# Cross-window attention and a routed mixture-of-experts layer with shared expert

A Trainium2 kernel in raw Bass, and a series of changes to it. Each change is traced through the code, then its result is given.

The kernel normalises 2048 tokens, computes windowed attention in two branches over two batches, and sends each token to 6 of 16 experts beside a shared expert that sees every token. Routing on the vector queue turns expert counts into rows of `xs_dram`; the gpsimd queue scatters 96 blocks of token rows there, and SP loads the 128-row tiles into a ring of seven `xg` slots. The tensor engine writes projections, gate, up and down products into PSUM banks, which the scalar and vector engines read out, and SP stores the results to `y_dram` through four `y_s` slots. The gpsimd queue then gathers those rows into seven places, and `add_results` sums them into `yacc`. All queues run independently and are ordered by explicit semaphore counts such as `sent`, `mid_ok`, `put`, `got`, `qkv_ps` and `qkv_ok`.

## The inputs

The reference program's inputs, by name, type and shape:

~~~text
L0_attn_x: float32 [2, 1024, 256]
L0_attn_qkv_w: float32 [16, 48]
L0_attn_conv_w0: float32 [8, 1, 3, 3]
L0_attn_conv_b0: float32 [8]
L0_attn_conv_w1: float32 [8, 1, 3, 3]
L0_attn_conv_b1: float32 [8]
L0_attn_proj_w: float32 [16, 16]
L0_attn_proj_b: float32 [16]
L0_attn_ln_w: float32 [16]
L0_attn_ln_b: float32 [16]
L0_ffn_gate_weight: float32 [16, 256]
L0_ffn_e_score_correction_bias: float32 [16]
L0_ffn_gate_proj: float32 [16, 176, 256]
L0_ffn_up_proj: float32 [16, 176, 256]
L0_ffn_down_proj: float32 [16, 256, 176]
L0_ffn_shared_gate_w: float32 [352, 256]
L0_ffn_shared_up_w: float32 [352, 256]
L0_ffn_shared_down_w: float32 [256, 352]
~~~

## The kernel

This version passes the check below. Parts that the changes do not touch are left out, as marked.

~~~python
from contextlib import ExitStack
import concourse.bass as bass
from concourse import mybir
F32 = mybir.dt.float32
F32R = mybir.dt.float32r
I32 = mybir.dt.int32
ALU = mybir.AluOpType
ACT = mybir.ActivationFunctionType
AX = mybir.AxisListType
P = 128
B = 2
ROWS = 1024
H = 256
KT = H // P
T = B * ROWS
C = 16
TOK = H // C
WIN = 8
HD = C // 2
NE = 16
TOP = 6
I = 176
HALF = I // 2
SI = 2 * I
NBLK = 4
BT = T // NBLK
TILES = BT // P
SHARED = -(-SI // P)
UNITS = SHARED * NBLK
UP = 2 * KT * P
WTILE = UP + H
LN_EPS = 1e-5
COMBO = 3 * HD * P
NT = T * TOP // P + NE - 1
RT = NT + 1
KEEP = 8
REC = KT * 2 * I + 2 * H
XW = H + NE
RING = 7
LEAD = 4
LANES = 6
FLIGHT_AHEAD, FLIGHT = 2, 3
PACED = 40
YRING = 4
WINDOW_OPS = (41, 41, 41, 41)
AHEAD = 11
SENT_BY = 32
MARKS = (5, 9, 12, 14, 15, 16)
PARTS = 7
READY = {0: MARKS[0] * TOP, MARKS[0] * TOP - NE + 1: MARKS[1] * TOP, MARKS[1] * TOP - NE + 1: TOK * TOP}
DONE = {first: min(mark * TOP + NE - 1, NT) for first, mark in zip((0,) + MARKS[1:], MARKS[1:])}
C_QKV, C_PROJ, C_GATE = 0, 3 * C, 4 * C
C_ROW = C_GATE + KT * NE
R_BIAS, R_LNW, R_LNB, R_PB, R_CW, R_CB = 0, NE, NE + C, NE + 2 * C, NE + 3 * C, NE + 3 * C + 6 * HD
CONSTS = C_ROW + R_CB + 1
WARM_UP, KEEP_WARM = 22, 10
VISITS = C // 2
SHARED_NORMS = range(4, VISITS)
LTS = 4
ROWS_AT = 6
QKV_JOBS = B * WIN * 2
EARLY_JOBS = QKV_JOBS // 2
FIRST_JOBS = 6
LO_POOL = 2
SILS = 3
ROUTE_PLAN = {-1: 23, 0: 1, 1: 18, 2: 14, 3: 12, 4: 12}
HEADS_PLAN = {7: 1, 8: 2, 9: 2, 10: 1, 11: 1}
TAIL = NE - 2
XCHUNKS = ((0, 4), (4, 10), (10, 16))
OUT_CHUNKS = ((0, 4), (4, 8), (8, 12), (12, 15), (15, 16))
ATTX_AT = {40: ((0, 0),), 41: ((0, 1),), 42: ((0, 2),), 43: ((0, 3),), 44: ((1, 0),), 45: ((1, 1),), 46: ((1, 2),), 47: ((1, 3),),
           65: ((2, 0),), 66: ((2, 1),), 67: ((2, 2),), 68: ((2, 3),), 84: ((3, 0), (3, 1)), 85: ((3, 2), (3, 3))}
TRANSPOSES_AT = {50: (0,), 51: (1,), 52: (2,), 53: (3,), 54: (4,), 55: (5,), 56: (6,), 57: (7,),
                 87: (8, 9), 88: (10, 11), 89: (12, 13), 90: (14, 15)}
XN_AT = 87
XN_OUT_AT = 32
FULL = T * TOP // P
PADS_AT = 2
PROJECTIONS_AT = {91 + j: (j,) for j in range(8)}
PROJECTION_WEIGHTS_AT = range(85, 89)
NORM_AT = 100
GROUPS = ((0, 3), (3, 6), (6, 9), (9, 12), (12, 14), (14, 15), (15, 16))
WIDE = 3
FETCHES = tuple((first, last, k) for first, last in GROUPS for k in range(TOP))
FEW, PLACES = 4, 7
ADD_AT = {}
for _n in range(24):
    ADD_AT.setdefault(76 + 14 * _n // 9, []).append(_n)
def place_of(n):
    return n % FEW if n < 2 * FEW else n % PLACES
def before_at(n):
    return next((m for m in range(n - 1, -1, -1) if place_of(m) == place_of(n)), None)
def fetched(n):
    return sum(last - first for first, last, _ in (FETCHES[m] for m in range(n + 1) if place_of(m) == place_of(n)))
def quota_until(t):
    return min(sum(WINDOW_OPS) - AHEAD, 7 * min(t, SENT_BY) // 4 + (19 * max(t - SENT_BY, 0) + 9) // 10)
def attention_quota(t):
    return quota_until(t + 1) - quota_until(t)
def late_jobs(s):
    if s not in range(5):
        return (), (), ()
    n = FIRST_JOBS + 2 * s
    return (n,), (), (n + 1,)
def on_vector(n):
    return n >= EARLY_JOBS and n % 4 == 3
def job(n):
    if n < EARLY_JOBS:
        return 0, n // 2, n % 2
    return 1, n % WIN, (n - EARLY_JOBS) // WIN
class Tally:
    def __init__(self):
        self.n = 0
    def add(self, k=1):
        self.n += k
    def value(self):
        return self.n
def build(nc, x, wall, wexp, consts, out):
    ctx = ExitStack()
    with ctx:
# ... lines 120 to 128 left out
        def sem(name):
            return ctx.enter_context(nc.semaphore(name))
        xn_dram = nc.dram_tensor("xn_dram", [T, H], F32).ap()
        xs_dram = nc.dram_tensor("xs_dram", [(NT + 1) * P, XW], F32).ap()
        y_dram = nc.dram_tensor("y_dram", [NT * P, H], F32).ap()
# ... lines 134 to 206 left out
        guA = [ctx.enter_context(nc.psum_tensor(f"gate{i}", [P, BT], F32)) for i in range(2)]
        guB = [ctx.enter_context(nc.psum_tensor(f"up{i}", [P, BT], F32)) for i in range(2)]
        ps_y = ctx.enter_context(nc.psum_tensor("ps_y", [P, TILES * H], F32))
        misc = [ctx.enter_context(nc.psum_tensor(f"misc{i}", [P, 512], F32)) for i in range(2)]
# ... lines 211 to 243 left out
        Z = qkv[:, 4096:8192]
        xn2 = qkv[:, 8192:12288]
        SC, VAL, PAIR, GS, GR, BEAT, EIGHT, SUM, ONE, TWO = 0, 256, 512, 896, 960, 1024, 1280, 1408, 1536, 1792
        MORE, SAME, COUNT = 512, 768, 1024
        prodf = prod[:, :, :].rearrange("p a b -> p (a b)")
        def area(a, n):
            return prodf[:, a:a + n]
        def ce(a):
            return area(a, 256).rearrange("p (c e) -> p c e", e=NE)
        def lane_runs():
            return [(slice(32 * a + b, 32 * a + 32, 2), b, slice(a, 64, 4)) for a in range(4) for b in range(B)]
        def by_lane(table, b, r):
            return table[ROWS * b:ROWS * (b + 1), :].rearrange("(c r) w -> r c w", c=C)[r]
        places = [gat[:, i, :] for i in range(FEW - 1)] + [spare[:, :], sc[:, 0:WIDE * H]] + [prod[:, i, H:H + WIDE * H] for i in range(2)]
        def bank(n):
            return (misc[1][:, :], ps_y[:, 0:2 * H], ps_y[:, 2 * H:4 * H])[n % 3]
        def normed(engine, n):
            both = sum(m in SHARED_NORMS for m in range(n + 1))
            engine.wait_ge(xn_ok, 2 * (n + 1) - both)
            if n in SHARED_NORMS:
                engine.wait_ge(xn_odd, both)
        def lt_bank(n):
            return (guA[0], guA[1], guB[0], guB[1])[n % LTS][0:2 * NE, 0:2 * P]
        def job_bank(n):
            if FIRST_JOBS <= n < EARLY_JOBS:
                return misc[1][:, :]
            if n < FIRST_JOBS:
                return (misc[1][:, :], ps_y[:, 0:2 * H], ps_y[:, 2 * H:4 * H])[n % 3]
            return (misc[1][:, :], misc[0][:, :], ps_y[:, 0:2 * H], ps_y[:, 2 * H:4 * H])[n % 4]
        def qkv_home(bt, i, jh, br):
            c0 = (bt * 2 + br) * COMBO
            home = qkv[:, c0:c0 + COMBO].rearrange("p (t d k) -> p t d k", t=3, d=HD)
            if br == 0:
                return home[:, :, :, i * 16 + jh * 8:i * 16 + jh * 8 + 8]
            return home.rearrange("p t d (j i) -> p i t d j", i=WIN)[:, i, :, :, jh * 8:jh * 8 + 8]
        def rounds(t, later):
            return t + later + 3
        def landed(engine, lanes, n):
            for i, lane in enumerate(lanes):
                if len(range(i, n, LANES)):
                    engine.wait_ge(lane, 16 * len(range(i, n, LANES)))
        def zero_tiles(engine, t0, t1, done):
            engine.dma_start(xs_dram[t0 * P:t1 * P, :].rearrange("(t p) w -> p t w", p=P),
                             zrow[:, :].unsqueeze(1).to_broadcast([P, t1 - t0, XW])).then_inc(done, 16)
        def zero_pads(engine, queue, quads):
            engine.wait_ge(pads_ok, 1)
            engine.wait_ge(tail_zeros, 16)
            regs = [engine.alloc_register(f"pad_at{quads[0]}_{i}") for i in range(4)]
            for e in quads:
                queue.load(regs, pad_row[0:1, e:e + 4])
                for reg in regs:
                    row0 = queue.snap(reg, min_val=0, max_val=NT * P)
                    engine.dma_start(xs_dram[bass.ds(row0, P), :], zrow[:, :]).then_inc(pad_zeros, 16)
        def zeros_left(engine):
            engine.wait_ge(tail_zeros, 16)
            engine.wait_ge(pad_zeros, 16 * NE)
        def load_x(engine, n, b_of):
            c0, c1 = XCHUNKS[n]
            for run, b, r in lane_runs():
                if b == b_of:
                    engine.dma_start(yacc[run, c0 * H:c1 * H].rearrange("p (c w) -> p c w", w=H),
                                     x[b].rearrange("(c r) w -> r c w", c=C)[r, c0:c1, :]).then_inc(x_in[n], 16)
        def store_out(engine, i, b, done):
            c0, c1 = OUT_CHUNKS[i]
            engine.wait_ge(norm_ok, (c1 - 1) // TILES + 1)
            engine.wait_ge(added, TOP * sum(first < c1 for first, _ in GROUPS))
            for run, b_of, r in lane_runs():
                if b_of == b:
                    engine.dma_start(out[b].rearrange("(c r) w -> r c w", c=C)[r, c0:c1, :],
                                     yacc[run, c0 * H:c1 * H].rearrange("p (c w) -> p c w", w=H)).then_inc(done, 16)
        block = ctx.enter_context(nc.Block())
        @block.sync
        def _(sp):
            for n in range(len(XCHUNKS)):
                load_x(sp, n, 0)
                if n == 1:
                    sp.dma_start(cst[:, :], consts).then_inc(cst_in, 16)
            for m in range(SHARED):
                sp.dma_start(raw[:, m, :], wall[m]).then_inc(raw_in[m], 16)
            sp.wait_ge(zeros, 1)
            zero_tiles(sp, FULL, NT + 1, tail_zeros)
            for e in range(TAIL):
                sp.dma_start(wrec[:, e * REC:(e + 1) * REC], wexp[:, e * REC:(e + 1) * REC]).then_inc(w_in, 16)
            zero_pads(sp, nc.sync, range(0, NE // 2, 4))
            sp.wait_ge(d_ok, UNITS)
            sp.wait_ge(erow_ps, 1)
            sp.wait_ge(rows_ok, 2)
            sp.wait_ge(weights_ok, 1)
            sp.wait_ge(m_ok, UNITS)
            sp.dma_start(wrec[:, TAIL * REC:], wexp[:, TAIL * REC:]).then_inc(tail_in, 16)
            sp.wait_ge(qkv_ps, QKV_JOBS - WIN)
            def load_tile(t):
                if t in READY:
                    landed(sp, sent, READY[t])
                if t >= RING:
                    sp.wait_ge(mid_ok, t - RING + 1)
                sp.dma_start(xg[:, t % RING, :], xs_dram[t * P:(t + 1) * P, :]).then_inc(xg_in[t % RING], 16)
            def store_tile(t):
                sp.wait_ge(y_sb, t + 1)
                sp.dma_start(y_dram[t * P:(t + 1) * P, :], y_s[:, t % YRING, :]).then_inc(put[t % YRING], 16)
            for t in range(LEAD):
                load_tile(t)
            for t in range(NT + 3):
                if t + LEAD < NT:
                    load_tile(t + LEAD)
                if t >= 3:
                    store_tile(t - 3)
                if t - XN_OUT_AT in range(2 * 4):
                    run, b, r = lane_runs()[t - XN_OUT_AT]
                    sp.dma_start(by_lane(xn_dram, b, r), xw[run, :, 0:H]).then_inc(xn_out, 16)
                if XN_AT <= t < XN_AT + 2 * 4:
                    sp.wait_ge(attx_ok, 16)
                    sp.wait_ge(xn_out, 16 * 8)
                    run, b, r = lane_runs()[t - XN_AT]
                    sp.dma_start(xn2[run, :], xn_dram[ROWS * b:ROWS * (b + 1), :].rearrange("(k m) w -> k (m w)", m=TOK)[r]
                                 ).then_inc(xn_in, 16)
            for i in range(len(OUT_CHUNKS)):
                store_out(sp, i, 0, out_sp)
            sp.wait_ge(out_sp, 16 * 4 * len(OUT_CHUNKS))
            for i in range(YRING):
                sp.wait_ge(put[i], 16 * len(range(i, NT, YRING)))
        @block.gpsimd
        def _(pool):
            nc.gpsimd.memset(ident[:, :], 0.0).then_inc(gen, 1)
            nc.gpsimd.memset(mask8[:, :], 1.0).then_inc(gen, 1)
            nc.gpsimd.memset(expo[:, :], -0.5).then_inc(gen, 1)
            nc.gpsimd.memset(zrow[:, :], 0.0).then_inc(zeros, 1)
            pool.wait_ge(gen, 3)
            nc.gpsimd.affine_select(out=ident[:, :], in_=ident[:, :], compare_op=ALU.not_equal, fill=1.0, base=0,
                                    pattern=[[-1, P]], channel_multiplier=1).then_inc(masks, 1)
            nc.gpsimd.affine_select(out=mask8[:, :], in_=mask8[:, :], compare_op=ALU.is_ge, fill=0.0, base=0,
                                    pattern=[[-C, WIN]], channel_multiplier=1).then_inc(gen, 1)
            pool.wait_ge(gen, 4)
            nc.gpsimd.affine_select(out=mask8[:, :], in_=mask8[:, :], compare_op=ALU.is_ge, fill=0.0, base=C - 1,
                                    pattern=[[C, WIN]], channel_multiplier=-1).then_inc(masks, 1)
            def power(q):
                c0, c1 = XCHUNKS[q]
                pool.wait_ge(stat, q + 1)
                nc.gpsimd.tensor_tensor(rstd[:, c0:c1], mv[:, c0:c1, 1], expo[:, 0:c1 - c0], ALU.pow).then_inc(rstd_ok, 1)
                pool.wait_ge(rstd_ok, q + 1)
                nc.gpsimd.tensor_tensor(mv[:, c0:c1, 0], mv[:, c0:c1, 0], rstd[:, c0:c1], ALU.mult).then_inc(shift_ok, 1)
            def split_lo(m):
                pool.wait_ge(wsplit_hi, m + 1)
                nc.gpsimd.tensor_tensor(w_lo[:, m, :], raw[:, m, :], w_hi[:, m, :].bitcast(F32), ALU.subtract
                                        ).then_inc(wsplit_lo, 1)
            def split_hi(m):
                pool.wait_ge(raw_in[m], 16)
                nc.gpsimd.tensor_copy(w_hi[:, m, :], raw[:, m, :]).then_inc(wsplit_hi, 1)
            def lo(u):
                pool.wait_ge(ihi_ok, u + 1)
                nc.gpsimd.tensor_tensor(in_lo[:, u % SILS, :], sil[:, u % SILS, :], in_hi[:, u % 2, :].bitcast(F32), ALU.subtract
                                        ).then_inc(ilo_ok, 1)
            nc.gpsimd.memset(prod[:, 1, 0:P], 1.0).then_inc(gen, 1)
            nc.gpsimd.memset(seg[:, :], 1.0).then_inc(gen, 1)
            nc.gpsimd.iota(lane_f[:, :], [[0, 1]], base=0, channel_multiplier=1,
                           allow_small_or_imprecise_dtypes=True).then_inc(tables, 1)
            pool.wait_ge(gen, 6)
            nc.gpsimd.affine_select(out=prod[:, 1, P:2 * P], in_=prod[:, 1, 0:P], compare_op=ALU.is_ge, fill=0.0, base=-1,
                                    pattern=[[1, P]], channel_multiplier=-1).then_inc(tables, 1)
            nc.gpsimd.memset(seg[:, :].rearrange("p (c e) -> p c e", e=NE)[:, :, 0:1], 0.0).then_inc(tables, 1)
            for q in range(len(XCHUNKS)):
                power(q)
            split_lo(0)
            for m in range(1, SHARED):
                split_hi(m)
                split_lo(m)
            for u in range(LO_POOL):
                lo(u)
            pool.wait_ge(pad_zeros, 16 * NE)
            normed(pool, VISITS - 1)
            pool.wait_ge(weights_ok, 1)
            for n in range(TOK * TOP):
                c, k = divmod(n, TOP)
                if n % (4 * TOP) == 0:
                    pool.wait_ge(slots_ok, c // 4 + 1)
                landed_one = n - (FLIGHT_AHEAD if n < PACED else FLIGHT)
                if landed_one >= 0:
                    pool.wait_ge(sent[landed_one % LANES], 16 * (landed_one // LANES + 1))
                if (n - PACED) * 3 // 5 > 0:
                    pool.wait_ge(mid_ok, (n - PACED) * 3 // 5)
                o = c * KEEP + k
                nc.gpsimd.indirect_dma_start(xs_dram[0:DONE[max(d for d in DONE if d <= c)] * P, :],
                                             bass.IndirectOffsetOnAxis(slot_i[:, o:o + 1], 0), xw[:, c, :], None
                                             ).then_inc(sent[n % LANES], 16)
            def stored(c):
                for i in range(YRING):
                    pool.wait_ge(put[i], 16 * len(range(i, DONE[c], YRING)))
            for n, (first, last, k) in enumerate(FETCHES):
                if k == 0 and first in DONE:
                    stored(first)
                if before_at(n) is not None:
                    pool.wait_ge(added, before_at(n) + 1)
                elif n >= FEW:
                    pool.wait_ge(att_ok, 2 * B)
                for c in range(first, last):
                    o, there = c * KEEP + k, (c - first) * H
                    nc.gpsimd.indirect_dma_start(places[place_of(n)][:, there:there + H], None,
                                                 y_dram[0:DONE[max(d for d in DONE if d <= first)] * P, :],
                                                 bass.IndirectOffsetOnAxis(slot_i[:, o:o + 1], 0)).then_inc(got[place_of(n)], 16)
        @block.scalar
        def _(act):
            def split_hi(m):
                act.wait_ge(raw_in[m], 16)
                nc.scalar.activation(w_hi[:, m, :], raw[:, m, :], ACT.Copy).then_inc(wsplit_hi, 1)
            def norm(n):
                act.wait_ge(shift_ok, [q for q in range(len(XCHUNKS)) if XCHUNKS[q][0] <= 2 * n][-1] + 1)
                for c in (2 * n,) if n in SHARED_NORMS else (2 * n, 2 * n + 1):
                    nc.scalar.activation(xw[:, c, 0:H], yacc[:, c * H:(c + 1) * H], ACT.Identity, bias=mv[:, c, 0:1],
                                         scale=rstd[:, c:c + 1]).then_inc(xn_ok, 1)
            def high(n):
                act.wait_ge(tp, n + 1)
                nc.scalar.activation(xT_hi[:, :, 2 * n * P:(2 * n + 2) * P].rearrange("p k (c l) -> p c k l", c=2),
                                     bank(n).rearrange("p (c k l) -> p c k l", c=2, k=KT), ACT.Copy).then_inc(hi_ok, 1)
            def logits_out(n):
                act.wait_ge(lt_ps, n + 1)
                if n >= LTS:
                    act.wait_ge(logit_ps, n - LTS + 1)
                nc.scalar.activation(lt[:, n % LTS, :], lt_bank(n), ACT.Copy).then_inc(lt_sb, 1)
            def qkv_store(n):
                bt, i, jh = job(n)
                act.wait_ge(qkv_ps, n + 1)
                src = job_bank(n)[:, 0:3 * C * WIN].rearrange("p (t r d j) -> p r t d j", t=3, r=2, j=WIN)
                for br in range(2):
                    last = nc.scalar.activation(qkv_home(bt, i, jh, br), src[:, br], ACT.Copy)
                last.then_inc(qkv_ok, 1)
            def exponentials(b):
                act.wait_ge(sub_ok, b + 1)
                nc.scalar.activation(sc[:, :], sc[:, :], ACT.Exp, scale=HD ** -0.5).then_inc(exp_ok, 1)
            def silu(u):
                act.wait_ge(g_ps, u + 1)
                if u >= SILS:
                    act.wait_ge(d_ok, u - SILS + 1)
                nc.scalar.activation(sil[:, u % SILS, :], guA[u % 2][:, :], ACT.Silu).then_inc(sil_ok, 1)
            def hi(u):
                if u >= 2:
                    act.wait_ge(d_ok, u - 1)
                act.wait_ge(m_ok, u + 1)
                nc.scalar.activation(in_hi[:, u % 2, :], sil[:, u % SILS, :], ACT.Copy).then_inc(ihi_ok, 1)
            load_x(act, 0, 1)
            act.wait_ge(zeros, 1)
            nc.scalar.activation(idle[:, :], zrow[:, 0:1], ACT.Sigmoid)
            for n in range(1, len(XCHUNKS)):
                load_x(act, n, 1)
            norm(0)
# ... lines 488 to 497 left out
            high(VISITS - 1)
            for n in range(VISITS - 3, VISITS):
                logits_out(n)
            act.wait_ge(logit_ps, VISITS)
            nc.scalar.activation(area(SC, 256), misc[0][:, 0:TOK * NE], ACT.Sigmoid).then_inc(sig_ok, 1)
            for u in range(UNITS):
                first, second, last = late_jobs(u - 2)
                silu(u)
                for n in range(FIRST_JOBS) if u == 1 else first:
                    qkv_store(n)
                if u:
                    hi(u - 1)
                if u == PADS_AT:
                    zero_pads(act, nc.scalar, range(NE // 2, NE, 4))
                for n in second + last:
                    qkv_store(n)
            hi(UNITS - 1)
            act.wait_ge(d_ok, UNITS)
            zeros_left(act)
            act.wait_ge(rows_ok, 2)
            for n in range(EARLY_JOBS, QKV_JOBS):
                if not on_vector(n):
                    qkv_store(n)
            def columns(t):
                if t - 3 in EXP_AT:
                    act.wait_ge(xt_sb, t)
                act.wait_ge(second_ps, rounds(t, -2))
                nc.scalar.activation(xgT[:, t % 2, :], guB[t % 2][:, 0:H], ACT.Copy).then_inc(xt_sb, 1)
            def gate(t):
                act.wait_ge(first_ps, t + 1)
                if t >= 2:
                    act.wait_ge(mid_ok, t - 1)
                nc.scalar.activation(gate_s[:, t % 2, :], guA[t % 2][:, 0:I], ACT.Silu).then_inc(gate_ok, 1)
            def middle(t):
                if t in EXP_AT:
                    act.wait_ge(it_sb, t)
                act.wait_ge(first_ps, t + 3)
                nc.scalar.activation(interT[:, t % 2, :], ps_y[0:HALF, t % 2 * 2 * H + H:(t % 2 + 1) * 2 * H], ACT.Copy).then_inc(it_sb, 1)
# ... lines 536 to 591 left out
            for i in range(len(OUT_CHUNKS)):
                store_out(act, i, 1, out_act)
            act.wait_ge(out_act, 16 * 4 * len(OUT_CHUNKS))
        @block.tensor
        def _(pe):
# ... lines 597 to 618 left out
            def logits_back(n):
                pe.wait_ge(lt_sb, n + 1)
                if n == 0:
                    pe.wait_ge(both_ok, 1)
                for i in range(2):
                    c = 2 * n + i
                    last = nc.tensor.matmul(misc[0][:, c * NE:(c + 1) * NE], lt[:, n % LTS, i * P:(i + 1) * P], both[:, :],
                                            start=True, stop=True, skip_group_check=True)
                last.then_inc(logit_ps, 1)
            def qkv_job(n):
                bt, i, jh = job(n)
                if n == 0:
                    pe.wait_ge(blk_ok, 1)
                    pe.wait_ge(lo_ok, VISITS)
                if n < FIRST_JOBS:
                    before = n - 3
                elif n < EARLY_JOBS:
                    before = n - 1 if n > FIRST_JOBS else FIRST_JOBS - 3
                else:
                    before = n - 4 if n >= EARLY_JOBS + 4 else EARLY_JOBS - 1
                if n == EARLY_JOBS + 1:
                    pe.wait_ge(rows_ok, 2)
                if n == EARLY_JOBS + 2:
                    pe.wait_ge(y_ok, NBLK)
                if before >= 0:
                    if on_vector(before):
                        pe.wait_ge(qkv_odd, (before - EARLY_JOBS) // 4 + 1)
                    else:
                        pe.wait_ge(qkv_ok, before + 1 - max(before + 1 - EARLY_JOBS, 0) // 4)
                for q, (xs, ws) in enumerate(((xT_hi, blk_hi), (xT_lo, blk_hi), (xT_hi, blk_lo))):
                    last = nc.tensor.matmul(job_bank(n)[:, 0:3 * C * WIN], xs[:, jh, 2 * i + bt:T:16], ws[:, :], start=(q == 0), stop=(q == 2))
                last.then_inc(qkv_ps, 1)
            def prefix():
# ... lines 652 to 656 left out
                nc.tensor.matmul(misc[0][:, NE:wide].rearrange("p (c e) -> p c e", e=NE), all1[:, :],
                                 upto_c[:, :, 0:TOK - 1].rearrange("p e c -> p c e"), start=False, stop=True, skip_group_check=True)
                for n, mark in enumerate(MARKS):
                    last = nc.tensor.matmul(misc[0][:, wide + n * NE:wide + (n + 1) * NE], all1[:, :], upto_c[:, :, mark - 1],
                                            start=True, stop=True, skip_group_check=True)
                last.then_inc(prefix_ps, 1)
            def expert_rows():
                pe.wait_ge(ediag_ok, 1)
                nc.tensor.matmul(misc[0][:, 384:512], all1[:, :], ediag[:, :], start=True, stop=True,
                                 skip_group_check=True).then_inc(erow_ps, 1)
            def gate_up(u, between):
                tile, b = u % SHARED, u // SHARED
                if u >= 2:
                    pe.wait_ge(m_ok, u - 1)
                else:
                    pe.wait_ge(lt_sb, VISITS)
                pe.wait_ge(lo_ok, VISITS if b else 2)
                pe.wait_ge(wsplit_lo, tile + 1)
                for a, (ps, done) in enumerate(((guA[u % 2], g_ps), (guB[u % 2], u_ps))):
# ... lines 676 to 683 left out
            def down(u):
# ... lines 685 to 688 left out
                if u == 0:
                    pe.wait_ge(lo_ok, VISITS)
                    pe.wait_ge(qkv_ok, FIRST_JOBS)
                if u < LO_POOL:
                    pe.wait_ge(ilo_ok, u + 1)
# ... lines 694 to 728 left out
            def columns(t):
                pe.wait_ge(xg_in[t % RING], 16 * (t // RING + 1))
                if t >= 2:
                    pe.wait_ge(xt_sb, t - 1)
                for k in range(KT):
                    last = nc.tensor.transpose(guB[t % 2][:, k * P:(k + 1) * P], xg[:, t % RING, k * P:(k + 1) * P], ident[:, :])
                return last
# ... lines 736 to 754 left out
            def down_tile(t, record):
                pe.wait_ge(it_sb, t + 1)
                for k in range(2):
                    last = nc.tensor.matmul(ps_y[:, t % 2 * 2 * H:t % 2 * 2 * H + H], interT[:, t % 2, k * P:(k + 1) * P],
                                            wrec[0:HALF, bass.ds(record + KT * 2 * I + k * H, H)], start=(k == 0), stop=(k == 1))
                return last
# ... lines 761 to 813 left out
        def _(dve):
            mine = Tally()
            def do(ins):
                ins.then_inc(step, 1)
                mine.add()
            def settle(but=0):
                dve.wait_ge(step, mine.value() - but)
            def tt(o, a, b, op, but=0):
                settle(but)
                do(nc.vector.tensor_tensor(o, a, b, op))
# ... lines 824 to 841 left out
            def norm(n):
                dve.wait_ge(shift_ok, [q for q in range(len(XCHUNKS)) if XCHUNKS[q][0] <= 2 * n][-1] + 1)
                c = 2 * n + 1
                nc.vector.tensor_scalar(xw[:, c, 0:H], yacc[:, c * H:(c + 1) * H], rstd[:, c:c + 1], mv[:, c, 0:1], ALU.mult, ALU.add
                                        ).then_inc(xn_odd, 1)
            def sum_of_both():
                dve.wait_ge(masks, 1)
                nc.vector.tensor_tensor(both[:, :], ident[0:2 * NE, 0:NE], ident[0:2 * NE, NE:2 * NE], ALU.add).then_inc(both_ok, 1)
            def gate_weights():
                dve.wait_ge(cst_in, 16)
                gate = cst[:, C_GATE:C_GATE + KT * NE].rearrange("p (k e) -> p k e", k=KT)
                do(nc.vector.tensor_copy(gw[:, :, 0:NE], gate))
                settle()
                nc.vector.tensor_tensor(gw[:, :, NE:2 * NE], gate, gw[:, :, 0:NE].bitcast(F32), ALU.subtract).then_inc(gw_ok, 1)
# ... lines 856 to 865 left out
            def projection_weights():
# ... lines 867 to 888 left out
                nc.vector.tensor_tensor(prow[:, :].rearrange("p (j c) -> p j c", c=C), hi_row.unsqueeze(1).to_broadcast([2, WIN, C]),
                                        lo_row.unsqueeze(1).to_broadcast([2, WIN, C]), ALU.add).then_inc(proj_ok, 1)
            def dispatch_constants():
                dve.wait_ge(tables, 3)
                do(nc.vector.tensor_copy(all1[:, :], prod[:, 1, 0:P]))
                do(nc.vector.tensor_copy(begins[:, 0, 0:NE], zrow[:, 0:NE]))
                nc.vector.tensor_copy(tri[:, :], prod[:, 1, P:2 * P]).then_inc(tri_ok, 1)
# ... lines 896 to 910 left out
            def eights(values):
                settle()
                for c in range(TOK):
                    do(nc.vector.max(area(EIGHT + c * KEEP, KEEP), values[:, c, :]))
                    if c % 4 == 3:
                        yield
            def routing():
# ... lines 918 to 968 left out
                settle()
                do(nc.vector.tensor_reduce(total, comb, AX.X, ALU.add))
                settle()
                do(nc.vector.tensor_scalar_add(total, total, 1e-20))
                settle()
                do(nc.vector.reciprocal(total, total))
                settle()
                nc.vector.scalar_tensor_tensor(xw[:, :, H:XW], comb, 2.5, total.unsqueeze(2).to_broadcast([P, TOK, NE]), ALU.mult,
                                               ALU.mult).then_inc(weights_ok, 1)
                yield
                counts = misc[0][:, TOK * NE:(TOK + len(MARKS)) * NE]
                upto, tiles, begin, shift, work = (begins[:, i, :] for i in range(5))
                every_part = slice(NE, (PARTS + 1) * NE)
                dve.wait_ge(prefix_ps, 1)
                do(nc.vector.tensor_copy(whole[:, 0:2 * NE], counts[:, 0:2 * NE]))
                do(nc.vector.tensor_scalar(whole[:, 2 * NE:], counts[:, NE:], P - 1.0, None, ALU.add))
                settle()
                do(nc.vector.tensor_scalar(whole[:, :], whole[:, :], 7, None, ALU.logical_shift_right))
                settle()
                do(nc.vector.tensor_copy(upto[:, every_part], whole[:, :]))
                yield
                tt(tiles[:, every_part], upto[:, every_part], upto[:, 0:PARTS * NE], ALU.subtract)
                settle()
                do(nc.vector.tensor_tensor_scan(work[:, every_part], all1[:, 0:PARTS * NE].bitcast(F32), tiles[:, every_part], 0.0,
                                                ALU.mult, ALU.add))
                tt(begin[:, every_part], work[:, every_part], tiles[:, every_part], ALU.subtract)
                tt(shift[:, every_part], begin[:, every_part], upto[:, 0:PARTS * NE], ALU.subtract)
                yield
                later = slice(2 * NE, (PARTS + 1) * NE)
                tt(work[:, later], shift[:, later], shift[:, NE:PARTS * NE], ALU.subtract)
                do(nc.vector.tensor_scalar(tiles[:, NE:PARTS * NE], upto[:, NE:PARTS * NE], float(P), None, ALU.mult))
                settle(1)
                do(nc.vector.tensor_scalar(shift[:, NE:2 * NE], shift[:, NE:2 * NE], float(P), 1.0, ALU.mult, ALU.add))
                settle()
                do(nc.vector.tensor_scalar(work[:, later], work[:, later], float(P), None, ALU.mult))
                yield
                inner, end, base = (begins_left[0:1, a:b] for a, b in ((0, (PARTS - 1) * NE), ((PARTS - 1) * NE, PARTS * NE),
                                                                      (PARTS * NE, (PARTS + 1) * NE)))
                do(nc.vector.tensor_tensor(inner.rearrange("p (n e) -> p n e", e=NE),
                                           upto[0:1, NE:PARTS * NE].rearrange("p (n e) -> p n e", e=NE),
                                           upto[0:1, PARTS * NE:].unsqueeze(1).to_broadcast([1, PARTS - 1, NE]), ALU.is_lt))
                do(nc.vector.tensor_scalar(base, upto[0:1, PARTS * NE:], 1.0, float(P), ALU.max, ALU.mult))
                tt(inner, inner, work[0:1, later], ALU.mult)
                settle()
                do(nc.vector.tensor_reduce(end, inner.rearrange("p (n e) -> p e n", e=NE), AX.X, ALU.add))
                settle()
                do(nc.vector.scalar_tensor_tensor(end, end, -1.0 - P, shift[0:1, NE:2 * NE], ALU.add, ALU.add))
                settle()
                nc.vector.tensor_tensor(pad_row[:, :], end, base, ALU.add).then_inc(pads_ok, 1)
                yield
                def every(ap, n):
                    return ap[:, n * NE:(n + 1) * NE].unsqueeze(1).to_broadcast([P, TOK, NE])
                dve.wait_ge(weights_ok, 1)
                pos = misc[0][:, 0:TOK * NE].rearrange("p (c e) -> p c e", e=NE)
                beyond = (VAL, MORE, SAME, COUNT, ONE, SC)
                for n, to in enumerate(beyond):
                    do(nc.vector.tensor_tensor(ce(to), pos, every(tiles, n + 1), ALU.is_ge))
                    yield
                do(nc.vector.tensor_tensor(ce(TWO), pos, every(shift, 1), ALU.add))
                yield
                settle(1)
                for n, to in enumerate(beyond):
                    do(nc.vector.tensor_tensor(ce(to), ce(to), every(work, n + 2), ALU.mult))
                    yield
                settle(3)
# ... lines 1034 to 1043 left out
                yield
                tt(ce(TWO), ce(TWO), ce(beyond[1]), ALU.add)
                yield
                tt(area(TWO, 256), area(TWO, 256), chosen, ALU.mult)
                yield
                settle()
                for c in range(TOK):
                    do(nc.vector.max(area(EIGHT + c * KEEP, KEEP), ce(TWO)[:, c, :]))
                    if c % 4 == 3:
                        some = slice((c - 3) * KEEP, (c + 1) * KEEP)
# ... lines 1054 to 1056 left out
                        yield
                one = work[:, 0:1]
                do(nc.vector.tensor_scalar(tiles[:, every_part], begin[:, every_part], lane_f[:, 0:1], None, ALU.is_le))
                settle()
# ... lines 1061 to 1070 left out
            def tile_experts():
                dve.wait_ge(weights_ok, 1)
                dve.wait_ge(erow_ps, 1)
                nc.vector.tensor_scalar(w_row[:, :], misc[0][0:1, 384:384 + RT], float(REC), None, ALU.mult).then_inc(rows_ok, 1)
                nc.vector.tensor_scalar(e_row[:, :], misc[0][0:1, 384:384 + RT], float(H), None, ALU.add).then_inc(rows_ok, 1)
            def mult(u):
                dve.wait_ge(u_ps, u + 1)
                dve.wait_ge(sil_ok, u + 1)
                nc.vector.tensor_tensor(sil[:, u % SILS, :], guB[u % 2][:, :], sil[:, u % SILS, :], ALU.mult).then_inc(m_ok, 1)
            def lo(u):
                dve.wait_ge(ihi_ok, u + 1)
                nc.vector.tensor_tensor(in_lo[:, u % SILS, :], sil[:, u % SILS, :], in_hi[:, u % 2, :].bitcast(F32), ALU.subtract
                                        ).then_inc(ilo_dve, 1)
# ... lines 1084 to 1106 left out
            def qkv_store(n):
                bt, i, jh = job(n)
                dve.wait_ge(qkv_ps, n + 1)
                src = job_bank(n)[:, 0:3 * C * WIN].rearrange("p (t r d j) -> p r t d j", t=3, r=2, j=WIN)
                for br in range(2):
                    last = nc.vector.tensor_copy(qkv_home(bt, i, jh, br), src[:, br])
                last.then_inc(qkv_odd, 1)
            def keys(ap, d):
                return ap.rearrange("p (d w k) -> p d k w", d=HD, k=WIN)[:, d]
            def attention():
                kwq = "p (k w q) -> p k w q"
                for b in range(2 * B):
# ... lines 1119 to 1125 left out
                    def score(d, but):
                        to = s if d == 0 else prod[:, d % 2, :]
                        qd = q.rearrange("p (d w q) -> p d w q", d=HD, q=WIN)[:, d]
                        tt(to.rearrange(kwq, k=WIN, q=WIN), qd.unsqueeze(1).to_broadcast([P, WIN, 16, WIN]),
                           keys(k, d).unsqueeze(3).to_broadcast([P, WIN, 16, WIN]), ALU.mult, but)
# ... lines 1131 to 1149 left out
                    settle()
                    nc.vector.tensor_tensor(sk, sk, tm.unsqueeze(1).to_broadcast([P, WIN, P]), ALU.subtract).then_inc(sub_ok, 1)
                    yield
                    br = b % 2
# ... lines 1154 to 1172 left out
                    def value(n, but):
                        pk = sk[:, n].rearrange("p (w q) -> p w q", q=WIN)
                        vk = vv.rearrange("p (d w k) -> p k d w", d=HD, k=WIN)[:, n]
                        tt(prod[:, n % 2, :].rearrange("p (d w q) -> p d w q", d=HD, q=WIN),
                           pk.unsqueeze(1).to_broadcast([P, HD, 16, WIN]), vk.unsqueeze(3).to_broadcast([P, HD, 16, WIN]),
                           ALU.mult, but)
# ... lines 1179 to 1192 left out
            def middle(t, weight):
                dve.wait_ge(gate_ok, t + 1)
                nc.vector.scalar_tensor_tensor(inter_s[:, t % 2, :], guA[t % 2][:, I:2 * I], xg[:, t % RING, bass.ds(weight, 1)],
                                               gate_s[:, t % 2, :], ALU.mult, ALU.mult).then_inc(mid_ok, 1)
            def tile_columns(t):
                dve.wait_ge(xt_sb, t)
                dve.wait_ge(second_ps, rounds(t, -2))
                nc.vector.tensor_copy(xgT[:, t % 2, :], guB[t % 2][:, 0:H]).then_inc(xt_sb, 1)
            def tile_middle(t):
                if t:
                    dve.wait_ge(it_sb, t)
                dve.wait_ge(first_ps, t + 3)
                nc.vector.tensor_copy(interT[:, t % 2, :], ps_y[0:HALF, t % 2 * 2 * H + H:(t % 2 + 1) * 2 * H]).then_inc(it_sb, 1)
            def tile_result(t):
                if t:
                    dve.wait_ge(y_sb, t)
                dve.wait_ge(second_ps, rounds(t, 3))
                if t >= YRING:
                    dve.wait_ge(put[t % YRING], 16 * (t // YRING))
                nc.vector.tensor_copy(y_s[:, t % YRING, :], ps_y[:, t % 2 * 2 * H:t % 2 * 2 * H + H]).then_inc(y_sb, 1)
# ... lines 1213 to 1215 left out
            def projected(j):
                dve.wait_ge(sq_ok, j + 1)
                nc.vector.tensor_tensor(Zt[:, 32 * j:32 * j + 32, :], misc[j % 2][:, :].rearrange("p (t c) -> p t c", c=C),
                                        row[:, R_LNW:R_LNW + C].unsqueeze(1).to_broadcast([P, 32, C]), ALU.mult).then_inc(z_sb, 1)
                do(nc.vector.tensor_reduce(var[:, 32 * j:32 * j + 32],
                                           xrow[:, j * 512:(j + 1) * 512].rearrange("p (t c) -> p t c", c=C), AX.X, ALU.add))
# ... lines 1222 to 1252 left out
            def add_results(n):
                first, last, _ = FETCHES[n]
                acc = yacc[:, first * H:last * H]
                dve.wait_ge(got[place_of(n)], 16 * fetched(n))
                if sums.value():
                    dve.wait_ge(added, sums.value())
                if parts.value():
                    dve.wait_ge(norm_ok, parts.value())
                nc.vector.tensor_tensor(acc, acc, places[place_of(n)][:, 0:(last - first) * H], ALU.add).then_inc(added, 1)
                sums.add()
            route = routing()
# ... lines 1264 to 1319 left out
EXP_AT = {next(t for t in range(1, NT) if quota_until(t - 1) >= sum(WINDOW_OPS[:b]) + 17 - AHEAD): b for b in range(2 * B)}
def kernel(**inputs):
# ... lines 1322 to 1325 left out
    def tiles_up(w):
        w = np.concatenate([w, np.zeros((-len(w) % P, H), w.dtype)])
        return w.reshape(-1, P, KT, P).transpose(0, 3, 2, 1)
    def tiles_down(w):
        w = np.concatenate([w, np.zeros((-len(w) % P, H), w.dtype)])
        return w.reshape(-1, P, H)
# ... lines 1332 to 1343 left out
    bias = np.tile(np.concatenate([a["L0_attn_conv_b0"], a["L0_attn_conv_b1"]]), WIN)[:, None]
    gate = a["L0_ffn_gate_weight"].T.reshape(KT, P, NE).transpose(1, 0, 2).reshape(P, KT * NE)
    consts = np.ascontiguousarray(np.concatenate(
        [np.tile(a["L0_attn_qkv_w"], (WIN, 1)), np.tile(a["L0_attn_proj_w"], (WIN, 1)), gate,
# ... lines 1348 to 1350 left out
    args = [nc.dram_tensor(k, v.shape, mybir.dt.from_np(v.dtype), kind="ExternalInput").ap() for k, v in arrays.items()]
    o = nc.dram_tensor("out", (B, ROWS, H), F32, kind="ExternalOutput").ap()
# ... lines 1353 to 1356 left out
~~~

## The check

Each version is built for the chip and then run in the instruction-level simulator with its race detector on. The run must end, and the outputs must be finite and agree with the reference within bounds. A version can fail by a data race (a PSUM bank conflict among them), a semaphore race, a deadlock, NaN or inf, wrong values, a read of memory that it has not written, or a refusal by the build. The simulator fills memory that was never written with NaN and refuses most reads of bytes that still belong to an earlier tile.

## Change 1, to the kernel above

~~~diff
--- before.py
+++ after.py
@@ -39,7 +39,7 @@
 RING = 7
 LEAD = 4
 LANES = 6
-FLIGHT_AHEAD, FLIGHT = 2, 3
+FLIGHT_AHEAD, FLIGHT = 3, 3
 PACED = 40
 YRING = 4
 WINDOW_OPS = (41, 41, 41, 41)
@@ -75,7 +75,6 @@
 XN_AT = 87
 XN_OUT_AT = 32
 FULL = T * TOP // P
-PADS_AT = 2
 PROJECTIONS_AT = {91 + j: (j,) for j in range(8)}
 PROJECTION_WEIGHTS_AT = range(85, 89)
 NORM_AT = 100
@@ -285,15 +284,6 @@
         def zero_tiles(engine, t0, t1, done):
             engine.dma_start(xs_dram[t0 * P:t1 * P, :].rearrange("(t p) w -> p t w", p=P),
                              zrow[:, :].unsqueeze(1).to_broadcast([P, t1 - t0, XW])).then_inc(done, 16)
-        def zero_pads(engine, queue, quads):
-            engine.wait_ge(pads_ok, 1)
-            engine.wait_ge(tail_zeros, 16)
-            regs = [engine.alloc_register(f"pad_at{quads[0]}_{i}") for i in range(4)]
-            for e in quads:
-                queue.load(regs, pad_row[0:1, e:e + 4])
-                for reg in regs:
-                    row0 = queue.snap(reg, min_val=0, max_val=NT * P)
-                    engine.dma_start(xs_dram[bass.ds(row0, P), :], zrow[:, :]).then_inc(pad_zeros, 16)
         def zeros_left(engine):
             engine.wait_ge(tail_zeros, 16)
             engine.wait_ge(pad_zeros, 16 * NE)
@@ -324,7 +314,14 @@
             zero_tiles(sp, FULL, NT + 1, tail_zeros)
             for e in range(TAIL):
                 sp.dma_start(wrec[:, e * REC:(e + 1) * REC], wexp[:, e * REC:(e + 1) * REC]).then_inc(w_in, 16)
-            zero_pads(sp, nc.sync, range(0, NE // 2, 4))
+            sp.wait_ge(pads_ok, 1)
+            sp.wait_ge(tail_zeros, 16)
+            regs = [sp.alloc_register(f"pad_at{i}") for i in range(4)]
+            for e in range(0, NE, 4):
+                nc.sync.load(regs, pad_row[0:1, e:e + 4])
+                for reg in regs:
+                    row0 = nc.sync.snap(reg, min_val=0, max_val=NT * P)
+                    sp.dma_start(xs_dram[bass.ds(row0, P), :], zrow[:, :]).then_inc(pad_zeros, 16)
             sp.wait_ge(d_ok, UNITS)
             sp.wait_ge(erow_ps, 1)
             sp.wait_ge(rows_ok, 2)
@@ -507,8 +504,6 @@
                     qkv_store(n)
                 if u:
                     hi(u - 1)
-                if u == PADS_AT:
-                    zero_pads(act, nc.scalar, range(NE // 2, NE, 4))
                 for n in second + last:
                     qkv_store(n)
             hi(UNITS - 1)
~~~

The change has SP zero the pad rows of all sixteen experts instead of sharing them with the scalar engine, and raises FLIGHT_AHEAD from 2 to 3. Two things are to be checked: whether SP can wait on pads_ok and issue every pad_zeros write without holding back work those waits depend on, and whether each sent wait still identifies its own scatter with three in flight over LANES.

Above `sp.wait_ge(pads_ok, 1)` SP has issued its x loads, `cst`, the `raw` loads, the tail zeros and 14 `wrec` loads. `pads_ok` is raised on the vector queue by the addition into `pad_row`. Below the wait stand the `wrec` tail, tile loads and later stores, none of which feeds that addition. Four quads of four registers make 16 writes, so `pad_zeros` reaches 16 x 16 = 256, the `16 * NE` that the gpsimd queue and `zeros_left` await. Every term of `pad_row` is a multiple of 128 once +1 and -1 cancel, so each write covers exactly one whole tile, the last one of an expert that has tokens, and `tail_zeros` at 16 puts the earlier zeroing first. SP holds back nothing it needs.

`landed_one` is now n - 3 for every n. Scatter 9 waits for `sent[0]` at 32; only scatters 0 and 6 have been issued on that lane, and scatter 0 was awaited before scatter 3. The lane's next scatter is 12, issued after the wait. At most one scatter per lane is in flight, so each count names its own.

Verdict: it passes the check.

Result: the version passed the check.

## Change 2, on top of change 1

~~~diff
--- before.py
+++ after.py
@@ -39,8 +39,8 @@
 RING = 7
 LEAD = 4
 LANES = 6
-FLIGHT_AHEAD, FLIGHT = 3, 3
-PACED = 40
+FLIGHT = 2
+PACED = 36
 YRING = 4
 WINDOW_OPS = (41, 41, 41, 41)
 AHEAD = 11
@@ -413,7 +413,7 @@
                 c, k = divmod(n, TOP)
                 if n % (4 * TOP) == 0:
                     pool.wait_ge(slots_ok, c // 4 + 1)
-                landed_one = n - (FLIGHT_AHEAD if n < PACED else FLIGHT)
+                landed_one = n - FLIGHT
                 if landed_one >= 0:
                     pool.wait_ge(sent[landed_one % LANES], 16 * (landed_one // LANES + 1))
                 if (n - PACED) * 3 // 5 > 0:
@@ -425,6 +425,8 @@
             def stored(c):
                 for i in range(YRING):
                     pool.wait_ge(put[i], 16 * len(range(i, DONE[c], YRING)))
+            issued = []
+            arrived = [0] * PLACES
             for n, (first, last, k) in enumerate(FETCHES):
                 if k == 0 and first in DONE:
                     stored(first)
@@ -434,6 +436,11 @@
                     pool.wait_ge(att_ok, 2 * B)
                 for c in range(first, last):
                     o, there = c * KEEP + k, (c - first) * H
+                    if len(issued) >= FLIGHT:
+                        place, count = issued[-FLIGHT]
+                        pool.wait_ge(got[place], 16 * count)
+                    arrived[place_of(n)] += 1
+                    issued.append((place_of(n), arrived[place_of(n)]))
                     nc.gpsimd.indirect_dma_start(places[place_of(n)][:, there:there + H], None,
                                                  y_dram[0:DONE[max(d for d in DONE if d <= first)] * P, :],
                                                  bass.IndirectOffsetOnAxis(slot_i[:, o:o + 1], 0)).then_inc(got[place_of(n)], 16)
~~~

The change sets one FLIGHT of 2, lowers PACED to 36, and makes each gather wait on got for the gather issued two before it. Two things are to be checked: whether the mid_ok counts awaited under the new PACED are reachable from scatters already issued, and whether each got[place] value awaited can be reached only once the named gather has landed, whatever else is in flight there.

With `PACED = 36` scatter 38 is the first to wait on `mid_ok`, for 1. Scatter 53 waits for 17 * 3 // 5 = 10 and scatter 95 for 59 * 3 // 5 = 35. `READY` lets tiles 0 to 14 load after 30 scatters and tiles 15 to 38 after 54. Scatters below 54 therefore ask for 10 of 15 loadable tiles at most, and the rest for 35 of 39, so these counts are reachable.

Fetch 0 is group `(0, 3)` with k = 0 at place 0, and its loop issues three gathers that each add 16 to `got[0]`. The first two meet no `got` wait, since `len(issued)` is 0 and then 1. Before the third, `issued[-FLIGHT]` is (0, 1), so the queue waits for `got[0]` at 16 while gathers one and two are both in flight on it.

The Trainium skill's DMA: Bandwidth & Descriptors page states that two DMAs sharing one semaphore can fill the lower count together, each engine adding 1. Either gather can meet the 16. `add_results` still awaits `16 * fetched(n)`, so on a chip only the pacing loosens, but the wait names no single gather.

Verdict: it fails with a semaphore race.

Result: the version failed with a semaphore race.

~~~text
SemaphoreRace: Pool (I-1287) waits for semaphore $133 got0 >= 16, which can be met by Pool (I-1281) (incremented it to 16) and also by Pool (I-1284) (incremented it to 32): on hardware the wait may pass after either.
~~~

## Change 3, on top of change 1

~~~diff
--- before.py
+++ after.py
@@ -626,9 +626,9 @@
                     pe.wait_ge(blk_ok, 1)
                     pe.wait_ge(lo_ok, VISITS)
                 if n < FIRST_JOBS:
-                    before = n - 3
+                    before = -1
                 elif n < EARLY_JOBS:
-                    before = n - 1 if n > FIRST_JOBS else FIRST_JOBS - 3
+                    before = n - 1 if n > FIRST_JOBS else 0
                 else:
                     before = n - 4 if n >= EARLY_JOBS + 4 else EARLY_JOBS - 1
                 if n == EARLY_JOBS + 1:
@@ -997,20 +997,6 @@
                 settle()
                 do(nc.vector.tensor_scalar(work[:, later], work[:, later], float(P), None, ALU.mult))
                 yield
-                inner, end, base = (begins_left[0:1, a:b] for a, b in ((0, (PARTS - 1) * NE), ((PARTS - 1) * NE, PARTS * NE),
-                                                                      (PARTS * NE, (PARTS + 1) * NE)))
-                do(nc.vector.tensor_tensor(inner.rearrange("p (n e) -> p n e", e=NE),
-                                           upto[0:1, NE:PARTS * NE].rearrange("p (n e) -> p n e", e=NE),
-                                           upto[0:1, PARTS * NE:].unsqueeze(1).to_broadcast([1, PARTS - 1, NE]), ALU.is_lt))
-                do(nc.vector.tensor_scalar(base, upto[0:1, PARTS * NE:], 1.0, float(P), ALU.max, ALU.mult))
-                tt(inner, inner, work[0:1, later], ALU.mult)
-                settle()
-                do(nc.vector.tensor_reduce(end, inner.rearrange("p (n e) -> p e n", e=NE), AX.X, ALU.add))
-                settle()
-                do(nc.vector.scalar_tensor_tensor(end, end, -1.0 - P, shift[0:1, NE:2 * NE], ALU.add, ALU.add))
-                settle()
-                nc.vector.tensor_tensor(pad_row[:, :], end, base, ALU.add).then_inc(pads_ok, 1)
-                yield
                 def every(ap, n):
                     return ap[:, n * NE:(n + 1) * NE].unsqueeze(1).to_broadcast([P, TOK, NE])
                 dve.wait_ge(weights_ok, 1)
~~~

The change drops the waits on earlier stores for the first qkv jobs, loosens the one at FIRST_JOBS, and deletes the instructions in routing that compute pad_row. Two things are to be checked: whether each of the first jobs writes its job_bank only after qkv_store has read the bank's previous result, and whether pad_row is written and pads_ok reaches 1 before SP needs them.

`job_bank` puts jobs 0 to 5 on three banks by n % 3, so jobs 0 and 3 both write `misc[1][:, :]`. The scalar engine reads job 0 in `qkv_store(0)` at u == 1, after `act.wait_ge(qkv_ps, n + 1)`, a count of 1 that job 0's last matmul supplies. With `before = -1` the tensor engine skips the `qkv_ok` wait, so job 3 follows job 2 and its three matmuls write columns 0 to 383 of that bank. Nothing orders them against the read in `qkv_store(0)`.

The Trainium skill's PSUM page says two engines on one bank and quadrant at once collide without arbitration; besides, job 3's `start=(q == 0)` replaces job 0's result. Job 6, also in `misc[1]`, now waits only for `qkv_ok` at 1.

The deleted addition into `pad_row` carried `then_inc(pads_ok, 1)`, so SP would also stop at `sp.wait_ge(pads_ok, 1)` and issue no pad write. That second fault is met later: the first qkv jobs and their stores use no pad rows, and `qkv_store(0)` stands ahead of `zeros_left(act)`.

Verdict: it fails with a data race.

Result: the version failed with a data race.

~~~text
PsumBankConflict: PSUM bank conflict (core 0): Activation READ(misc1) and the earlier PE WRITE(misc1) both use PSUM bank 7, partitions 0-31, and nothing orders them: the earlier instruction is PE instruction #148 and engine Activation is only synchronized with PE instructions through #139. Two engines may not access one 2048-byte PSUM bank within the same 32-partition quadrant at the same time, reads included and whether or not their bytes overlap (here partitions 0-127 on PE and 0-127 on Activation): the bank is one single-ported RAM per partition and the hardware does not arbitrate. On trn2 the NEFF runs to completion and NRT reports TRAINIUM_NC_ERROR_TYPE_PSUM_COLLISION (NRT_EXEC_COMPLETED_WITH_ERR, code 1004), a colliding read can return corrupted data and a colliding Activation or DVE write is mostly dropped; measured for every pairing of a PE write, an Activation read or write and a DVE read or write in one block, clean across quadrants and across banks. Order the two with a semaphore wait, or put them on different banks. (neuron-cc's scheduler fences such pairs, in a pass concourse does not run; Tile serializes the accesses to each PSUM bank.)
[cut]
~~~

## Change 4, on top of change 1

~~~diff
--- before.py
+++ after.py
@@ -39,8 +39,8 @@
 RING = 7
 LEAD = 4
 LANES = 6
-FLIGHT_AHEAD, FLIGHT = 3, 3
-PACED = 40
+FLIGHT = 2
+PACED = 36
 YRING = 4
 WINDOW_OPS = (41, 41, 41, 41)
 AHEAD = 11
@@ -413,7 +413,7 @@
                 c, k = divmod(n, TOP)
                 if n % (4 * TOP) == 0:
                     pool.wait_ge(slots_ok, c // 4 + 1)
-                landed_one = n - (FLIGHT_AHEAD if n < PACED else FLIGHT)
+                landed_one = n - FLIGHT
                 if landed_one >= 0:
                     pool.wait_ge(sent[landed_one % LANES], 16 * (landed_one // LANES + 1))
                 if (n - PACED) * 3 // 5 > 0:
@@ -425,6 +425,8 @@
             def stored(c):
                 for i in range(YRING):
                     pool.wait_ge(put[i], 16 * len(range(i, DONE[c], YRING)))
+            issued = []
+            arrived = [0] * PLACES
             for n, (first, last, k) in enumerate(FETCHES):
                 if k == 0 and first in DONE:
                     stored(first)
@@ -432,6 +434,8 @@
                     pool.wait_ge(added, before_at(n) + 1)
                 elif n >= FEW:
                     pool.wait_ge(att_ok, 2 * B)
+                if n:
+                    pool.wait_ge(got[place_of(n - 1)], 16 * fetched(n - 1))
                 for c in range(first, last):
                     o, there = c * KEEP + k, (c - first) * H
                     nc.gpsimd.indirect_dma_start(places[place_of(n)][:, there:there + H], None,
~~~

The change sets one FLIGHT of 2 and PACED of 36 for the scatters, makes each fetch wait for the previous fetch's got total, and adds two lists, issued and arrived. Two things are to be checked: whether 16 * fetched(n - 1) is exactly what got[place_of(n - 1)] reaches when that fetch has landed, and whether the mid_ok counts awaited under the new PACED are reachable from scatters already issued.

`fetched(n - 1)` sums `last - first` over all fetches up to n - 1 at the same place, and each gather adds 16 to that place's `got`. Before fetch 1 the wait is for 16 * 3 = 48 on `got[0]`, where exactly three gathers have been issued. Before fetch 9, `place_of(8)` is 1, where fetches 1, 5 and 8 have issued nine gathers, and the wait is for 144. The awaited count is always everything issued on that semaphore, so no partial mixture reaches it. Those gathers need nothing further from the queue, so the wait ends. `issued` and `arrived` are build-time lists and emit no instruction.

For the scatters, `READY` opens tiles 0 to 14 after 30 have landed and tiles 15 to 38 after 54. Under `PACED = 36` scatter 38 asks for `mid_ok` 1 and scatter 53 for 10, below 15; scatter 95 asks for 35, below 39. With two in flight, lane (n - 2) % 6 receives its next scatter at n + 4, so every `sent` count is its own as well.

Verdict: it passes the check.

Result: the version passed the check.

## Change 5, on top of change 1

~~~diff
--- before.py
+++ after.py
@@ -39,7 +39,7 @@
 RING = 7
 LEAD = 4
 LANES = 6
-FLIGHT_AHEAD, FLIGHT = 3, 3
+FLIGHT_AHEAD, FLIGHT = 2, 3
 PACED = 40
 YRING = 4
 WINDOW_OPS = (41, 41, 41, 41)
@@ -1002,7 +1002,6 @@
                 do(nc.vector.tensor_tensor(inner.rearrange("p (n e) -> p n e", e=NE),
                                            upto[0:1, NE:PARTS * NE].rearrange("p (n e) -> p n e", e=NE),
                                            upto[0:1, PARTS * NE:].unsqueeze(1).to_broadcast([1, PARTS - 1, NE]), ALU.is_lt))
-                do(nc.vector.tensor_scalar(base, upto[0:1, PARTS * NE:], 1.0, float(P), ALU.max, ALU.mult))
                 tt(inner, inner, work[0:1, later], ALU.mult)
                 settle()
                 do(nc.vector.tensor_reduce(end, inner.rearrange("p (n e) -> p e n", e=NE), AX.X, ALU.add))
~~~

The change returns FLIGHT_AHEAD to 2 and deletes the tensor_scalar whose output is base in routing. Two things are to be checked: whether the settle() counts around inner and end still order each producer before its reader, and whether base holds 128 times each expert's tiles, at least one, when the addition into pad_row reads it.

`do` adds 1 to `step` on the chip and 1 to the build-time `Tally`, so removing one `do` lowers both sides together. The comparison into `inner` is counted, and `tt(inner, inner, work[0:1, later], ALU.mult)` settles on it before reading. A `settle()` also stands before the reduction into `end`, before the `scalar_tensor_tensor` on `end`, and before the final addition. The producers that remain are ordered ahead of their readers. `FLIGHT_AHEAD` at 2 only shortens the scatter queue: lane (n - 2) % 6 gets no further scatter before n + 4.

`begins_left` on partition 0 is cut into `inner` at columns 0 to 95, `end` at 96 to 111 and `base` at 112 to 127. The deleted line was the instruction that filled `base` with 128 times at least one tile. What is left writes `inner` twice and `end` twice, so columns 112 to 127 receive nothing here. `nc.vector.tensor_tensor(pad_row[:, :], end, base, ALU.add)` still takes them as its second input. It reads 16 floats of SBUF that no printed line has written by then, before `pads_ok` lets SP load any row from `pad_row`.

Verdict: it reads memory that it has not written, or goes out of bounds.

Result: the version read memory that it had not written, or went out of bounds.

~~~text
RuntimeError: Attempt to read data for sbuf tensor sc_52 (id: 9) accessed memory that's uninitialized
~~~
